# A change to a kernel

A Trainium2 kernel in Tile. Each change is traced through the code before it is run; then its result is given, and at the end why.

## The inputs

From the reference program:

~~~python
kernel_name = 'mk_gnn_ffn_d1_gnn_r8_d2da37'
~~~

The reference program's inputs, by name, type and shape:

~~~text
x: float32 [6250, 256]
src: int32 [200000]
dst: int32 [200000]
L0_gnn_W1: float32 [256, 256]
L0_gnn_b1: float32 [256]
L0_gnn_W2: float32 [256, 256]
L0_gnn_b2: float32 [256]
L0_gnn_W3: float32 [256, 256]
L0_gnn_b3: float32 [256]
L0_ffn_attention_mask: float32 [8, 1, 1, 512]
L0_ffn_wr: float32 [256, 1]
L0_ffn_br: float32 [1]
L0_ffn_w1: float32 [256, 1024]
L0_ffn_b1: float32 [1024]
L0_ffn_w2: float32 [1024, 256]
L0_ffn_b2: float32 [256]
~~~

## The kernel

This version passes the check below. Parts that the changes do not touch are left out, as marked.

~~~python
from contextlib import ExitStack
from math import ceil, sqrt
import concourse.bass as bass
import concourse.tile as tile
from concourse import mybir
from concourse.bass import ds
from concourse._compat import with_exitstack
FP = mybir.dt.float32
FR = mybir.dt.float32r
F16 = mybir.dt.float16
BF = mybir.dt.bfloat16
I32 = mybir.dt.int32
U16 = mybir.dt.uint16
AF = mybir.ActivationFunctionType
AX = mybir.AxisListType
OP = mybir.AluOpType
PSUM = bass.MemoryType.PSUM
DRAM = bass.MemoryType.DRAM
P = 128
# ... lines 20 to 25 left out
NT = (N + P - 1) // P
NP = NT * P
# ... lines 28 to 37 left out
RC = 200
RN = E // RC
K = 12
WMAX = 4
# ... lines 42 to 47 left out
BANK = 512
# ... lines 49 to 51 left out
def windows():
    banks = []
    for t in range(DENSE):
        n = P
        best = None
        for width in (4, 3, 2):
            made = []
            for d in range(0, n, width):
                w = min(width, n - d)
                a = t * P + d
                made.append((a, w, chunks_of(a, a + w)))
# ... lines 63 to 66 left out
        per = BANK // (NT * width)
        banks.append([made[i : i + per] for i in range(0, len(made), per)])
    return banks
BANKS = windows()
# ... lines 71 to 75 left out
SD = ceil(len(SLOTS) / P)
CHUNKS = [(t, k, n) for t in range(DENSE, NT) for n in [chunks_of(t * P, t * P + P)] for k in range(n)]
SC = SD + ceil(len(CHUNKS) / P)
SLOTS += [None] * (SD * P - len(SLOTS)) + [(t * P, P, k) for t, k, _ in CHUNKS]
SLOTS += [None] * (SC * P - len(SLOTS))
TILES = [[slot[0] // P for slot in SLOTS[c : c + P] if slot] for c in range(0, SC * P, P)]
SPAN = max(max(t) - min(t) for t in TILES) + 1
TILE0 = [min(min(t), NT - SPAN) for t in TILES]
WIDTHS = sorted({bank[0][1] for t in BANKS for bank in t}) + [P]
# ... lines 85 to 104 left out
):
    nc = tc.nc
    keep = ctx.enter_context(tc.tile_pool(name="keep", bufs=1))
    dram = ctx.enter_context(tc.tile_pool(name="c_dram", bufs=1, space=DRAM))
    work = ctx.enter_context(tc.tile_pool(name="c_work", bufs=2))
    small = ctx.enter_context(tc.tile_pool(name="c_small", bufs=4))
    ps_t = ctx.enter_context(tc.tile_pool(name="c_ps_t", bufs=2, space=PSUM))
    rows = dram.tile([NP, 2 * D + 1], FP, name="c_rows")
    counts = dram.tile([DENSE, P, NT * P], F16, name="counts")
# ... lines 114 to 118 left out
    b1p = build.enter_context(tc.tile_pool(name="b1p", bufs=1))
    codes = b1p.tile([P, 2, SD * P], F16, name="codes")
    hots = ExitStack()
    b2p = hots.enter_context(tc.tile_pool(name="b2p", bufs=2))
    f3p = hots.enter_context(tc.tile_pool(name="f3p", bufs=2))
    raws = ExitStack()
    raw = raws.enter_context(tc.tile_pool(name="raw", bufs=1)).tile([P, NT, D], FP, name="raw")
    at = b1p.tile([P, SC], I32, name="at")
    plan_sb = b1p.tile([P, 3 + SPAN, SC], FP, name="plan_sb")
    front = ExitStack()
    f1p = front.enter_context(tc.tile_pool(name="f1p", bufs=1, side="right"))
    f2p = front.enter_context(tc.tile_pool(name="f2p", bufs=2, side="right"))
    f4p = front.enter_context(tc.tile_pool(name="f4p", bufs=8, side="right"))
    ps_f = front.enter_context(tc.tile_pool(name="ps_f", bufs=2, space=PSUM))
    ps_x = front.enter_context(tc.tile_pool(name="ps_x", bufs=4, space=PSUM))
    ordered = {mybir.EngineType.PE, mybir.EngineType.Activation, mybir.EngineType.DVE, mybir.EngineType.Pool}
    guard = ExitStack()
    guard.enter_context(tc.manual_schedule(engines=ordered))
    XG = 7
    dst_rows = dst.rearrange("(r c) -> r c", c=RC)
    HP = 125
    HC = RN // HP
    head_i = f1p.tile([HP, HC], I32, name="head_i")
    with nc.allow_non_contiguous_dma(reason="the first of each row"):
        nc.sync.dma_start(head_i, dst_rows[:, 0:1].rearrange("(j p) one -> p (j one)", p=HP))
    def load_x(a):
        xt = f2p.tile([P, XG, D], FP, name="c_xt", bufs=3)
        full = XG if a + XG < NT else XG - 1
        nc.sync.dma_start(xt[:, :full, :], x[a * P : (a + full) * P, :].rearrange("(t p) d -> p t d", p=P))
        if full < XG:
            nc.vector.memset(xt[96:, full, :], 0.0)
            nc.sync.dma_start(xt[:LAST, full, :], x[(NT - 1) * P :, :])
        return xt
    xts = {a: load_x(a) for a in (0, XG)}
    diff_i = keep.tile([P, P], I32, name="c_diff_i")
    nc.gpsimd.iota(diff_i, pattern=[[1, P]], base=0, channel_multiplier=-1)
    up_i = keep.tile([P, P], I32, name="up_i")
    nc.gpsimd.iota(up_i, pattern=[[1, P]], base=0, channel_multiplier=0)
    node_i = keep.tile([P, NT], I32, name="c_node_i")
    nc.gpsimd.iota(node_i, pattern=[[P, NT]], base=0, channel_multiplier=1)
    up_w = b1p.tile([P, NT * WMAX, 2], F16, name="up_w")
    up_l = b1p.tile([P, P, 2], F16, name="up_l")
    nc.gpsimd.iota(up_w, pattern=[[1, NT * WMAX], [0, 2]], base=1, channel_multiplier=0, allow_small_or_imprecise_dtypes=True)
    nc.gpsimd.iota(up_l, pattern=[[1, P], [0, 2]], base=0, channel_multiplier=0, allow_small_or_imprecise_dtypes=True)
    ones = keep.tile([P, P], FP, name="ones")
    nc.vector.memset(ones, 1.0)
    for name, past in (("dst", NOWHERE), ("src", 0)):
        p_end = small.tile([P, 1], I32, name=f"past_{name}")
        nc.vector.memset(p_end, past)
        nc.sync.dma_start(ends[name][E:, :], p_end)
    for name, t_in in (("dst", dst), ("src", src)):
        nc.sync.dma_start(ends[name][:E, 0].rearrange("(a b) -> a b", a=16), t_in.rearrange("(a b) -> a b", a=16))
    ident = keep.tile([P, P], FP, name="c_ident")
    nc.vector.tensor_scalar(ident, diff_i, 0.0, None, op0=OP.is_equal)
    above = keep.tile([P, P], FP, name="c_above")
    nc.vector.tensor_scalar(above, diff_i, 0.0, None, op0=OP.is_gt)
    upto_here = f1p.tile([P, P], FP, name="upto_here")
    nc.vector.tensor_scalar(upto_here, diff_i, 0.0, None, op0=OP.is_ge)
    up_f = keep.tile([P, P], FP, name="up_f")
    nc.vector.tensor_copy(up_f, up_i)
    node_f = keep.tile([P, NT], FP, name="node_f")
    nc.vector.tensor_copy(node_f, node_i)
    after_f = f1p.tile([P, NT], FP, name="after_f")
    nc.vector.tensor_scalar(after_f, node_i, 1.0, None, op0=OP.add)
    up1 = f1p.tile([P, P], FP, name="up1")
    nc.vector.tensor_scalar(up1, diff_i, 1.0, None, op0=OP.is_equal)
    last = f1p.tile([P, P], FP, name="last")
    nc.vector.tensor_scalar(last, diff_i, float(1 - P), None, op0=OP.is_equal)
    ident_h = keep.tile([P, P], F16, name="c_ident_h")
    nc.vector.tensor_copy(ident_h, ident)
    ident_r = keep.tile([P, P], FR, name="c_ident_r")
    nc.vector.tensor_copy(ident_r, ident)
    up_h = keep.tile([P, P], F16, name="up_h")
    nc.vector.tensor_scalar(up_h, up_i, 1.0, None, op0=OP.add)
    digits = keep.tile([P, len(DIGITS), DMAX], I32, name="digits")
    for i, (shift, n) in enumerate(DIGITS):
        nc.vector.tensor_scalar(digits[:, i, :n], up_i[:, 1 : n + 1], shift, None, op0=OP.logical_shift_left)
    wg_sb = {}
    bg_sb = {}
    def load_w(i, pool, queue):
        wg_sb[i] = pool.tile([P, KD, D], FP, name=f"c_wg{i}", bufs=1)
        queue.dma_start(wg_sb[i], w_g[i].rearrange("(k p) f -> p k f", p=P))
    def load_b(i, pool, queue):
        bg_sb[i] = pool.tile([P, D], FP, name=f"c_bg{i}", bufs=1)
        queue.dma_start(bg_sb[i], b_g[i][None, :].to_broadcast([P, D]))
    load_w(0, f1p, nc.scalar)
# ... lines 205 to 211 stand in the diff
    key = keep.tile([P, NT], FP, name="key")
    nc.vector.memset(key, LOWEST)
    deg = keep.tile([P, NT], FP, name="c_deg")
    dinv = keep.tile([P, NT], FP, name="c_dinv")
    source = keep.tile([P, (SC - SD) * P], I32, name="source")
    local = keep.tile([P, (SC - SD) * P], F16, name="local")
    bad = keep.tile([P, 2 + len(WIDTHS)], FP, name="bad")
    nc.vector.memset(bad, 0.0)
    def rsqrt(r, v, n):
        nc.scalar.activation(r, v, AF.Sqrt)
        refine(r, v, n)
    def refine(r, v, n):
        nc.vector.reciprocal(r, r)
        e = small.tile([P, NT], FP, name="c_newton")[:, :n]
        nc.vector.tensor_mul(e, r, r)
        nc.vector.tensor_mul(e, e, v)
        nc.vector.tensor_scalar(e, e, -0.5, 1.5, op0=OP.mult, op1=OP.add)
        nc.vector.tensor_mul(r, r, e)
    def turn(z):
        pt = ps_t.tile([P, 2, D], FP, name="c_pt")
        for k in range(KD):
            nc.tensor.transpose(pt[:, 0, k * P : (k + 1) * P], z[:, k * P : (k + 1) * P], ident)
        return pt
    def columns(pt, func):
        zt = work.tile([P, KD, P], FP, name="c_zt")
        nc.scalar.activation(zt, pt[:, 0, :].rearrange("p (k d) -> p k d", k=KD), func)
        return zt
    def times(pt, zt, w_sb):
        for k in range(KD):
            nc.tensor.matmul(pt[:, 1, :], zt[:, k, :], w_sb[:, k, :], start=(k == 0), stop=(k == KD - 1))
        return pt[:, 1, :]
    halves_i = f1p.tile([HP, 2, HC], I32, name="halves_i")
    nc.vector.tensor_scalar(halves_i[:, 0, :], head_i, P - 1, None, op0=OP.bitwise_and)
    nc.vector.tensor_scalar(halves_i[:, 1, :], head_i, 7, None, op0=OP.logical_shift_right)
    halves_f = f1p.tile([HP, 2, HC], FP, name="halves_f")
    nc.vector.tensor_copy(halves_f, halves_i)
    hot_h = []
    for i, n in ((0, P), (1, NT)):
        made = f1p.tile([HP, HC, n], BF, name=f"hot_h{i}")
        nc.vector.tensor_tensor(
            made, up_f[:HP, None, :n].to_broadcast([HP, HC, n]), halves_f[:, i, :, None].to_broadcast([HP, HC, n]), op=OP.is_equal
        )
        hot_h.append(made)
    ps_h = ps_f.tile([P, NT], FP, name="ps_f")
    for j in range(HC):
        nc.tensor.matmul(ps_h, hot_h[0][:, j, :], hot_h[1][:, j, :], start=(j == 0), stop=(j == HC - 1))
    here = f1p.tile([P, NT], FP, name="heads_here")
    nc.vector.tensor_copy(here, ps_h)
    ps_l = ps_f.tile([P, 2, NT], FP, name="ps_f")
    nc.tensor.matmul(ps_l[:, 0, :], upto_here, here, start=True, stop=True)
    nc.tensor.matmul(ps_l[:, 1, :], ones, here, start=True, stop=True)
    of_tile = f1p.tile([P, NT], FP, name="of_tile")
    nc.vector.tensor_copy(of_tile, ps_l[:, 1, :])
    c1 = f1p.tile([P, NT], FP, name="c1")
    nc.vector.tensor_tensor_scan(c1, ones[:, :NT], of_tile, 0.0, op0=OP.mult, op1=OP.add)
    nc.vector.tensor_sub(c1, c1, of_tile)
    nc.vector.tensor_add(c1, c1, ps_l[:, 0, :])
    nc.vector.tensor_scalar(c1, c1, -1.0, 0.0, op0=OP.add, op1=OP.max)
    r_i = f1p.tile([P, NT], I32, name="r_i")
    nc.vector.tensor_copy(r_i, c1)
    c2 = f1p.tile([P, NT], FP, name="c2")
    def fetch_rows(a):
        found = []
        for c in range(a, a + XG):
            row = f4p.tile([P, RC], I32, name="row")
            nc.gpsimd.indirect_dma_start(
                out=row, out_offset=None, in_=dst_rows,
                in_offset=bass.IndirectOffsetOnAxis(ap=r_i[:, c : c + 1], axis=0),
            )
            found.append(row)
        return found
    def seek(c, row):
        junk = f2p.tile([P, RC], BF, name="junk_r")
        nc.vector.tensor_scalar(
            junk, row.bitcast(U16)[:, ::2], after_f[:, c : c + 1], None,
            op0=OP.is_lt, op1=OP.add, accum_out=c2[:, c : c + 1],
        )
    mvs = {}
    def spread_of(t):
        a, j = t // XG * XG, t % XG
        if j == 0:
            mvs[a] = small.tile([P, XG, 2], FP, name="c_mv7")
        st = small.tile([P, 6], FP, name="c_bn")
        nc.vector.bn_stats(st, xts[a][:, j, :])
        nc.vector.bn_aggr(mvs[a][:, j, :], st)
    def roots(a):
        var = small.tile([P, XG], FP, name="c_var7")
        nc.vector.tensor_scalar(var, mvs[a][:, :, 1], EPS, None, op0=OP.add)
        rstd = small.tile([P, XG], FP, name="c_rstd7")
        nc.scalar.activation(rstd, var, AF.Sqrt)
        return var, rstd
    def scales(a, var, rstd):
        refine(rstd, var, XG)
        off = small.tile([P, XG], FP, name="c_off7")
        nc.vector.scalar_tensor_tensor(off, mvs[a][:, :, 0], -1.0, rstd, op0=OP.mult, op1=OP.mult)
        return rstd, off
    def in_order(i):
        OC = 400
        SR = E // (4 * OC)
        here = f2p.tile([P, OC], I32, name="here")[:SR, :]
        then = f2p.tile([P, OC], I32, name="then")[:SR, :]
        a = i * SR * OC
        nc.sync.dma_start(here, dst[a : a + SR * OC].rearrange("(p c) -> p c", p=SR))
        nc.sync.dma_start(then, ends["dst"][a + 1 : a + SR * OC + 1, 0].rearrange("(p c) -> p c", p=SR))
        down = f2p.tile([P, OC], BF, name="down")[:SR, :]
        downs = small.tile([P, 1], FP, name="c_downs")[:SR, :]
        nc.vector.tensor_tensor(down, here, then, op=OP.is_gt)
        nc.vector.tensor_reduce(downs, down, axis=AX.X, op=OP.add)
        nc.vector.tensor_add(bad[:SR, 0:1], bad[:SR, 0:1], downs)
    flow = {}
    def normal(t, rstd, off):
        a, j = t // XG * XG, t % XG
        z = f2p.tile([P, D], FP, name="c_z", bufs=4)
        nc.scalar.activation(z, xts[a][:, j, :], AF.Identity, scale=rstd[:, j : j + 1], bias=off[:, j : j + 1])
        pt = ps_x.tile([P, 2, D], FP, name="ps_x")
        for k in range(KD):
            nc.tensor.transpose(pt[:, 0, k * P : (k + 1) * P], z[:, k * P : (k + 1) * P], ident)
        flow[t] = pt
    def product(t):
        if t >= 0:
            times(flow[t], columns(flow[t], AF.Copy), wg_sb[0])
    def stored(t):
        if t >= 0:
            nc.scalar.activation(raw[:, t, :], flow.pop(t)[:, 1, :], AF.Copy)
    for t in range(XG):
        spread_of(t)
    scaled = scales(0, *roots(0))
    for a in range(0, NT, XG):
        found = fetch_rows(a)
        if a + XG < NT:
            for t in range(a + XG, a + 2 * XG):
                spread_of(t)
            root = roots(a + XG)
        for t in range(a, a + XG):
            normal(t, *scaled)
            product(t - 1)
            stored(t - 2)
            seek(t, found[t - a])
            if t == a + 1 and a + 2 * XG < NT:
                xts[a + 2 * XG] = load_x(a + 2 * XG)
        if a + XG < NT:
            scaled = scales(a + XG, *root)
        if 0 < a <= 4 * XG:
            in_order(a // XG - 1)
# ... lines 356 to 396 stand in the diff
    hl = hl_pool.tile([P, NT, 2, D], FR, name="hl")
    lay = ExitStack()
    later = {}
    ps_a = lay.enter_context(tc.tile_pool(name="c_ps_a", bufs=2, space=PSUM))
    steps = []
    behind = []
    def at_start(n, work, *args):
        behind.append((len(steps) + n, 0, work, args))
    def at_end(n, work, *args):
        behind.append((len(steps) + n, 1, work, args))
    def run(end):
        due = [w for w in behind if w[0] <= len(steps) and w[1] == end]
        behind[:] = [w for w in behind if w not in due]
        for _, _, work, args in due:
            work(*args)
    def next_step():
        run(1)
        steps.append(None)
        run(0)
    def finish():
        while behind:
            next_step()
    def onward(layer, t, pa):
        xt = None
        if layer == 2:
            n = P if t < NT - 1 else LAST
            xt = later["2"].tile([P, D], FP, name="c_xt2", bufs=4)
            if n < P:
                nc.vector.memset(xt[96:, :], 0.0)
            nc.sync.dma_start(xt[:n, :], x[t * P : t * P + n, :])
        at_end(1, total, layer, t, pa, xt)
    def total(layer, t, pa, xt):
        z = later["l2"].tile([P, D], FP, name="c_z3", bufs=3)
        nc.vector.scalar_tensor_tensor(z, pa[:, :D], dinv[:, t : t + 1], bg_sb[layer], op0=OP.mult, op1=OP.add)
        nc.vector.scalar_tensor_tensor(z, pa[:, D:], dinv[:, t : t + 1], z, op0=OP.mult, op1=OP.add)
        if layer < 2:
            at_start(2, turned, layer, t, z)
        else:
            residual(t, z, xt)
    def turned(layer, t, z):
        at_end(0, positive, layer, t, turn(z))
    def positive(layer, t, pt):
        at_start(2, multiplied, layer, t, pt, columns(pt, AF.Relu))
    def multiplied(layer, t, pt, zt):
        at_end(0, sent_on, layer, t, times(pt, zt, wg_sb[layer + 1]))
    def sent_on(layer, t, pm):
        h = later["l2"].tile([P, D], FP, name="c_h")
        nc.scalar.activation(h, pm, AF.Copy, scale=dinv[:, t : t + 1])
        nc.scalar.dma_start(sent[layer + 1][t * P : (t + 1) * P, :], h)
    def residual(t, z, xt):
        nc.vector.tensor_add(z, z, xt)
        st = small.tile([P, 6], FP, name="c_bn")
        nc.vector.bn_stats(st, z)
        mv = small.tile([P, 2], FP, name="c_mv")
        nc.vector.bn_aggr(mv, st)
        var = small.tile([P, 1], FP, name="c_var")
        nc.vector.tensor_scalar(var, mv[:, 1:2], EPS, None, op0=OP.add)
        at_end(1, rooted, t, z, mv, var)
    def rooted(t, z, mv, var):
        rstd = small.tile([P, 1], FP, name="c_rstd")
        nc.scalar.activation(rstd, var, AF.Sqrt)
        at_end(1, normalised, t, z, mv, var, rstd)
    def normalised(t, z, mv, var, rstd):
        refine(rstd, var, 1)
        ys = later["2"].tile([P, 2 * D + 1], FP, name="ys")
        more = small.tile([P, 2], FP, name="c_more")
        nc.vector.tensor_scalar(more[:, 0:1], rstd, 1.0, None, op0=OP.add)
        nc.vector.scalar_tensor_tensor(more[:, 1:2], mv[:, 0:1], -1.0, rstd, op0=OP.mult, op1=OP.mult)
        nc.vector.tensor_scalar(ys[:, :D], z, mv[:, 0:1], rstd, op0=OP.subtract, op1=OP.mult)
        junk = later["2"].tile([P, D], FP, name="junk_w")
        weight = small.tile([P, 1], FP, name="c_weight")
        nc.vector.scalar_tensor_tensor(junk, ys[:, :D], 1.0, wr_sb, op0=OP.mult, op1=OP.mult, accum_out=weight)
        nc.vector.tensor_add(ys[:, 2 * D :], weight, br_sb)
        n = P if t < NT - 1 else LAST
# ... lines 471 to 481 left out
    def fetch(layer, b):
# ... lines 483 to 486 left out
        for j in range(min(GB, len(CHUNKS) - b * GB)):
            i = b * GB + j
            out_j = messages[b][:, j].rearrange("p two d -> p (two d)") if layer == 0 else messages[b][:, j, :]
            nc.gpsimd.indirect_dma_start(
                out=out_j, out_offset=None, in_=sent[layer],
                in_offset=bass.IndirectOffsetOnAxis(ap=source[:, i : i + 1], axis=0),
# ... lines 493 to 512 left out
    def add_set(layer, b):
        pick, half = halves.pop(b)
        for j in range(min(GB, len(CHUNKS) - b * GB)):
# ... lines 516 to 518 left out
            nc.tensor.matmul(
                open_sums[t], pick[:, j, :], half[:, j].rearrange("p two d -> p (two d)"), start=(k == 0), stop=False
            )
            if k == of - 1:
                nc.tensor.matmul(
                    open_sums[t], ident_r, hl[:, t].rearrange("p two d -> p (two d)"), start=False, stop=True
# ... lines 525 to 537 left out
    ps_b = hots.enter_context(tc.tile_pool(name="ps_b", bufs=2, space=PSUM))
    later["g"] = hots.enter_context(tc.tile_pool(name="ps_g1", bufs=2, space=PSUM))
    hot = {}
    def one_hot(s):
        n = min(K, SD * P - s)
        assert {s // P, (s + n - 1) // P} <= columns_made
        wide = NT * max(WIDTH[s : s + K])
        made = []
        for up, cols, code, name in ((up_w, wide, codes[:, 0, s : s + n], "hot_w"), (up_l, P, codes[:, 1, s : s + n], "hot_l")):
            rows_k = b2p.tile([P, K // 2, up.shape[1], 2], F16, name=name)
            nc.vector.tensor_tensor(
                rows_k[:, : n // 2, :cols, :],
                up[:, None, :cols, :].to_broadcast([P, n // 2, cols, 2]),
                code.rearrange("p (k two) -> p k two", two=2)[:, :, None, :].to_broadcast([P, n // 2, cols, 2]),
                op=OP.is_equal,
            )
            made.append(rows_k)
        return made
    def count_bank(strip, t, bank, s):
        pb = ps_b.tile([P, BANK], FP, name="ps_b")
        at_c = 0
        for node, width, chunks in bank:
            for c in range(chunks):
                k = s % K
                if k == 0:
                    hot[s] = hot.pop(s, None) or one_hot(s)
                if k == K // 4 and s - k + K < len(WIDTH):
                    hot[s - k + K] = one_hot(s - k + K)
# ... lines 566 to 572 left out
                if k == K - 1:
                    hot.pop(s - K)
# ... lines 575 to 577 left out
        while i < len(bank):
# ... lines 579 to 581 left out
            nc.scalar.activation(
                strip[:, :, d0 : d0 + n * width].rearrange("p h (a j) -> p h a j", j=width),
# ... lines 584 to 589 left out
    def counted(strip, t):
        if MOST[t] * P >= EXACT:
            top = small.tile([P, 1], FP, name="top")
            large = max(a - t * P + w for bank in BANKS[t] for a, w, n in bank if n * P >= EXACT)
            nc.vector.tensor_reduce(top, strip[:, :, :large], axis=AX.XY, op=OP.max)
            nc.vector.tensor_scalar(top, top, float(EXACT), None, op0=OP.is_ge)
            nc.vector.tensor_add(bad[:, 1:2], bad[:, 1:2], top)
        nc.vector.tensor_add(strip[:, t, :], strip[:, t, :], ident_h)
        nc.sync.dma_start(counts[t], strip.rearrange("p h d -> p (h d)"))
    def piece_of(layer, counts_7, i):
        piece = later["l3"].tile([P, PIECE, P], FR, name="piece")
        if layer is None or i not in CASTS[layer]:
# ... lines 602 to 605 left out
    def add_up(pa, piece, i, parts, sources=range(NT // PIECE)):
        for j in parts:
            q = i * PIECE + j
            nc.tensor.matmul(
                pa, piece[:, j, :], hl[:, q].rearrange("p two d -> p (two d)"),
# ... lines 611 to 618 left out
    def prepare(layer, now, n, order, cast):
        made = ready(layer, now, now["due"][n + 1]) if n >= LATE[layer > 0] - 5 else []
        if n + AHEAD < len(order):
            cast(n + AHEAD)
        for m in made:
            if m:
                rest(*m)
    def take(a):
        got = {}
        for name in ("dst", "src"):
            got[name] = f3p.tile([P, P], I32, name=f"got_{name}")
            nc.gpsimd.indirect_dma_start(
                out=got[name], out_offset=None, in_=ends[name],
                in_offset=bass.IndirectOffsetOnAxis(ap=at[:, a : a + 1], axis=0),
            )
        return got
    def codes_of(a, got):
        base, width = plan_sb[:, 0, a : a + 1], plan_sb[:, 2, a : a + 1]
        both = f3p.tile([P, 2, P], FP, name="both", bufs=1)
        j1 = f3p.tile([P, P], FP, name="j1", bufs=1)
        nc.vector.tensor_scalar(j1, got["dst"], base, None, op0=OP.subtract)
        if a >= SD:
            nc.vector.tensor_copy(both[:, 1, :], got["src"])
            nc.vector.scalar_tensor_tensor(both[:, 0, :], j1, width, j1, op0=OP.is_le, op1=OP.mult)
        else:
            code = f3p.tile([P, P], FP, name="code", bufs=1)
            hi_i = f3p.tile([P, P], I32, name="hi_i", bufs=1)
            nc.vector.tensor_scalar(hi_i, got["src"], 7, None, op0=OP.logical_shift_right)
            nc.vector.scalar_tensor_tensor(both[:, 1, :], hi_i, float(-P), got["src"], op0=OP.mult, op1=OP.add)
            nc.vector.scalar_tensor_tensor(code, hi_i, width, j1, op0=OP.mult, op1=OP.add)
            nc.vector.scalar_tensor_tensor(j1, j1, width, j1, op0=OP.is_le, op1=OP.mult)
            nc.vector.tensor_scalar(hi_i, j1, 0.0, None, op0=OP.is_gt)
            nc.vector.tensor_mul(both[:, 0, :], code, hi_i)
        return both
    def flipped(a, both, bank=None):
        pt = ps_t.tile([P, 2, D], FP, name="c_pt")[:, 0, :] if bank is None else bank
        pt = pt.rearrange("p (two q) -> p two q", two=2)
        for k in range(2):
            nc.tensor.transpose(pt[:, k, :], both[:, k, :], ident)
        if bank is None:
            at_end(0, column, a, pt)
        else:
            column(a, pt)
    columns_made = set()
    def column(a, pt):
        columns_made.add(a)
        if a < SD:
            nc.scalar.activation(codes[:, :, a * P : (a + 1) * P], pt, AF.Copy)
        else:
            g = slice((a - SD) * P, (a - SD + 1) * P)
            nc.scalar.activation(local[:, g], pt[:, 0, :], AF.Copy)
            nc.scalar.activation(source[:, g], pt[:, 1, :], AF.Copy)
    def send_x(i):
        for t in range(i * XG, (i + 1) * XG):
            nc.scalar.activation(hl[:, t, 0, :], raw[:, t, :], AF.Copy, scale=dinv[:, t : t + 1])
            nc.vector.scalar_tensor_tensor(
                hl[:, t, 1, :], raw[:, t, :], dinv[:, t : t + 1], hl[:, t, 0, :].bitcast(FP), op0=OP.mult, op1=OP.subtract
            )
        nc.sync.dma_start(
            sent[0][i * XG * P : (i + 1) * XG * P, :].bitcast(FP).rearrange("(t p) d -> p t d", p=P),
            hl[:, i * XG : (i + 1) * XG].rearrange("p t two d -> p t (two d)").bitcast(FP),
        )
    now = {"fetched": 0, "halved": 0, "added": 0}
    strips = {}
    pieces = {}
    s = 0
    order = [(t, i) for t in TILES_BY for i in range(NS)]
    place = {}
    for t, u in zip(TILES_BY, TILES_BY[1:]):
        m = len(BANKS[u])
        for i in range(NS - AHEAD):
            place[t, i] = BANKS[u][m * i // (NS - AHEAD) : m * (i + 1) // (NS - AHEAD)]
    now["due"] = pace(len(order) - 2 * NS, LATE[0]) + [SETS] * 2 * NS
    def cast(n):
# ... lines 693 to 700 stand in the diff
            flipped(a, both, ps_b.tile([P, BANK], FP, name="ps_b")[:, : 2 * P])
        flips.clear()
    def next_column():
        nonlocal last_take
        if taken:
            a, got = taken.pop(0)
            flips.append((a, codes_of(a, got)))
            if last_take < len(columns_by):
                taken.append((columns_by[last_take], take(columns_by[last_take])))
# ... lines 710 to 719 stand in the diff
        s = count_bank(strips[first_tile], first_tile, bank, s)
        if k % 4 == 1 and k // 4 + 2 < NT // XG:
            send_x(k // 4 + 2)
    counted(strips[first_tile], first_tile)
    for k in range(2 + (len(BANKS[first_tile]) + 2) // 4, NT // XG):
        send_x(k)
    raws.close()
    later["l2"] = lay.enter_context(tc.tile_pool(name="l2p", bufs=2, side="right"))
    later["l3"] = lay.enter_context(tc.tile_pool(name="l3p", bufs=3, side="right"))
    firsts = ExitStack()
    later["2"] = firsts.enter_context(tc.tile_pool(name="firsts", bufs=2, side="right"))
    by_turn = [f3p, later["2"]]
    load_b(0, later["2"], nc.sync)
    load_w(1, later["2"], nc.sync)
    for n in range(AHEAD):
        cast(n)
    for n, (t, i) in enumerate(order):
        prepare(0, now, n, order, cast)
        flip()
        if taken and (taken[0][0] >= SD or (taken[0][0] - 2) * P <= s):
            next_column()
        if i == 0:
            pa = new_sums()
            u = TILES_BY[n // NS + 1] if n + NS < len(order) else None
            if u is not None:
                strips[u] = by_turn[(n // NS + 1) % 2].tile([P, NT, P], F16, name="strip", bufs=1)
        banks = place.get((t, i), [])
        m = max(1, len(banks))
        for k in range(m):
            if banks:
                s = count_bank(strips[u], u, banks[k], s)
            add_up(pa, pieces[n], i, range(PIECE * k // m, PIECE * (k + 1) // m))
        gathered(0, now, now["due"][n])
        if banks and i == NS - AHEAD - 1:
            counted(strips[u], u)
        pieces.pop(n)
        if i == NS - 1:
            onward(0, t, pa)
            strips.pop(t)
        next_step()
    finish()
    guard.close()
    firsts.close()
    hots.close()
    later["2"] = lay.enter_context(tc.tile_pool(name="later2", bufs=2))
    later["g"] = lay.enter_context(tc.tile_pool(name="ps_g2", bufs=2, space=PSUM))
    l8p = lay.enter_context(tc.tile_pool(name="l8p", bufs=8))
    w2p = lay.enter_context(tc.tile_pool(name="w2p", bufs=1))
    load_b(1, w2p, nc.sync)
    load_w(2, w2p, nc.sync)
    load_b(2, w2p, nc.sync)
    wr_sb = w2p.tile([P, D], FP, name="c_wr")
    nc.sync.dma_start(wr_sb, wr.rearrange("d o -> o d").to_broadcast([P, D]))
    def load(t, i):
        whole = l8p.tile([P, PIECE, P], F16, name="whole")
        nc.sync.dma_start(
            whole.rearrange("p h d -> p (h d)"), counts[t][:, i * PIECE * P : (i + 1) * PIECE * P]
        )
        return whole
    with tc.manual_schedule(engines=ordered):
        for layer in (1, 2):
            now = {"fetched": 0, "halved": 0, "added": 0}
            pieces = {}
            sources = SOURCES[layer - 1]
            order = [(t, i) for i in sources for t in range(2)]
            order += [(t, i) for t in range(2, DENSE) for i in range(NS)]
            now["due"] = pace(len(order), LATE[1])
            def arrive(i):
                for q in range(i * PIECE, (i + 1) * PIECE):
                    m = l8p.tile([P, D], FP, name="message")
                    nc.sync.dma_start(m, sent[layer][q * P : (q + 1) * P, :])
                    nc.scalar.activation(hl[:, q, 0, :], m, AF.Copy)
                    nc.vector.tensor_sub(hl[:, q, 1, :], m, hl[:, q, 0, :].bitcast(FP))
# ... lines 793 to 815 left out
    ps_o = ctx.enter_context(tc.tile_pool(name="c_ps_o", bufs=3, space=PSUM))
# ... lines 817 to 829 left out
    with nc.allow_non_contiguous_dma(reason="a small bias, by partition"):
# ... lines 831 to 833 left out
    def totals(part, n):
        ps = ps_o.tile([P, n], FP, name="c_po")
        nc.tensor.matmul(ps, ones, part, start=True, stop=True)
        return ps
    bits = ffn.tile([P, 1], I32, name="bits")
    over = small.tile([P, NT], FP, name="c_over")
    mine = small.tile([P, 1], FP, name="c_mine")
    nc.vector.tensor_scalar(over, key, 0.0, None, op0=OP.is_ge, op1=OP.add, accum_out=mine)
    minus = small.tile([P, 1], I32, name="c_minus")
# ... lines 843 to 845 left out
    for i, (shift, n) in enumerate(DIGITS):
        tried = small.tile([P, DMAX], I32, name="c_tried")[:, :n]
# ... lines 848 to 855 left out
        some = small.tile([P, DMAX], FP, name="c_some")[:, :n]
        nc.vector.tensor_reduce(some, reach, axis=AX.X, op=OP.add)
        enough = small.tile([P, DMAX], FP, name="c_enough")[:, :n]
        digit = small.tile([P, 1], FP, name="c_digit")
        nc.vector.tensor_scalar(enough, totals(some, n), float(TOP), None, op0=OP.is_ge, op1=OP.add, accum_out=digit)
        digit_i = small.tile([P, 1], I32, name="c_digit_i")
# ... lines 862 to 865 left out
    def places(marks, name):
        pl = ps_o.tile([P, NT], FP, name="c_po")
        nc.tensor.matmul(pl, above, marks, start=True, stop=True)
        sums = small.tile([P, NT], FP, name="c_sums")
        nc.vector.tensor_copy(sums, totals(marks, NT))
        upto = small.tile([P, NT], FP, name="c_upto")
        nc.vector.tensor_tensor_scan(upto, ones[:, :NT], sums, 0.0, op0=OP.mult, op1=OP.add)
        place = ffn.tile([P, NT], FP, name=name)
        nc.vector.tensor_sub(place, upto, sums)
# ... lines 875 to 879 left out
    more = small.tile([P, 1], FP, name="c_more")
    nc.vector.tensor_scalar(kept, key, least, None, op0=OP.is_gt, op1=OP.add, accum_out=more)
    left = small.tile([P, 1], FP, name="c_left")
    nc.vector.tensor_scalar(left, totals(more, 1), -1.0, float(TOP), op0=OP.mult, op1=OP.add)
    first = places(equal, "eq_place")
    nc.vector.tensor_scalar(first, first, left, None, op0=OP.is_lt)
    nc.vector.tensor_mul(first, first, equal)
    nc.vector.tensor_add(kept, kept, first)
    place = places(kept, "place")
    far = small.tile([P, NT], FP, name="c_far")
    nc.vector.tensor_scalar(far, kept, -FAR, FAR, op0=OP.mult, op1=OP.add)
# ... lines 891 to 902 left out
    nc.vector.tensor_tensor(node2[:, 0], hot, tile_of, op=OP.mult)
    nc.vector.tensor_scalar(node2[:, 1], hot, node_f[:, 0:1], None, op0=OP.mult)
    ps_p = ps_o.tile([P, 2, TC], FP, name="c_po")
    for a in range(0, NT, PIECE):
        row = ffn4.tile([P, PIECE, P // 2, 2], BF, name="pick_row", bufs=2)
        nc.vector.tensor_tensor(
            row,
            up_b.rearrange("p (c two) -> p c two", two=2)[:, None, :, :].to_broadcast([P, PIECE, P // 2, 2]),
# ... lines 911 to 913 left out
        for j in range(PIECE):
            t = a + j
            nc.tensor.matmul(
                ps_p, row[:, j].rearrange("p c two -> p (c two)"), node2[:, :, :, t], start=(t == 0), stop=(t == NT - 1)
# ... lines 918 to 920 left out
    nc.vector.scalar_tensor_tensor(picked, ps_p[:, 0, :], float(P), picked, op0=OP.mult, op1=OP.add)
    past = ffn.tile([P, TC], FP, name="past")
    nc.vector.tensor_scalar(past, node_f[:, :TC], float(TOP), float(N), op0=OP.is_ge, op1=OP.mult)
# ... lines 924 to 930 left out
    for g, n in enumerate(groups):
# ... lines 932 to 934 left out
        for j in range(n):
            ysg = ffn4.tile([P, 2 * D + 1], FP, name="ysg", bufs=8)
            nc.gpsimd.indirect_dma_start(
# ... lines 938 to 940 left out
                in_offset=bass.IndirectOffsetOnAxis(ap=pick[:, a + j : a + j + 1], axis=0),
            )
            got.append(ysg)
# ... lines 944 to 956 left out
        for j in range(n):
# ... lines 958 to 964 left out
            nc.vector.scalar_tensor_tensor(
                o, o, got[j][:, 2 * D :], got[j][:, D : 2 * D], op0=OP.mult, op1=OP.add
            )
            s = nc.gpsimd.indirect_dma_start(
                out=out,
                out_offset=bass.IndirectOffsetOnAxis(ap=pick[:, a + j : a + j + 1], axis=0),
# ... lines 971 to 978 left out
    nc.vector.tensor_reduce(against, bad, axis=AX.X, op=OP.add)
    nc.vector.tensor_scalar(flag, totals(against, 1)[:1, :], 0.0, None, op0=OP.is_gt)
# ... lines 981 to 1004 left out
):
    nc = tc.nc
    consts = ctx.enter_context(tc.tile_pool(name="consts", bufs=1))
# ... lines 1008 to 1010 left out
    small = ctx.enter_context(tc.tile_pool(name="small", bufs=4))
# ... lines 1012 to 1015 left out
    slots = dram.tile([NSLOT, 2], I32, name="slots")
# ... lines 1017 to 1035 left out
    above = consts.tile([P, P], FP, name="above")
    nc.vector.tensor_scalar(above, diff_i, 0.0, None, op0=OP.is_gt)
    upto = consts.tile([P, P], FP, name="upto")
    nc.vector.tensor_scalar(upto, diff_i, 0.0, None, op0=OP.is_ge)
    before = consts.tile([P, P], FP, name="before")
    nc.vector.tensor_scalar(before, diff_i, 0.0, None, op0=OP.is_lt)
# ... lines 1042 to 1047 left out
    sp = sort.enter_context(tc.tile_pool(name="sort", bufs=1))
# ... lines 1049 to 1060 left out
    for i in range(3):
        w_sb = consts.tile([P, KD, D], FP, name=f"wg{i}")
        nc.sync.dma_start(w_sb, w_g[i].rearrange("(k p) f -> p k f", p=P))
        wg_sb.append(w_sb)
        b_sb = consts.tile([P, D], FP, name=f"bg{i}")
        nc.sync.dma_start(b_sb, b_g[i][None, :].to_broadcast([P, D]))
        bg_sb.append(b_sb)
# ... lines 1068 to 1081 left out
    nc.sync.dma_start(slots.rearrange("(p k) two -> p (k two)", p=P), fill.rearrange("p k two -> p (k two)"))
    mine = sp.tile([P, NT], FP, name="mine")
    for t in range(NT):
        m = sp2.tile([P, EC], BF, name="mask")
        nc.vector.tensor_scalar(m, t_b, float(t), None, op0=OP.is_equal, op1=OP.add, accum_out=mine[:, t : t + 1])
    ps_pre = ps_m.tile([P, NT], FP, name="ps_m")
    nc.tensor.matmul(ps_pre, above, mine, start=True, stop=True)
# ... lines 1089 to 1098 left out
    nc.vector.tensor_tensor_scan(gend, ones[:, :NT], ng, 0.0, op0=OP.mult, op1=OP.add)
    first = sp.tile([P, NT], FP, name="first")
    nc.vector.tensor_sub(first, gend, ng)
    nc.vector.scalar_tensor_tensor(first, first, float(GE), pre, op0=OP.mult, op1=OP.add)
    nc.vector.tensor_scalar(first, first, -1.0, None, op0=OP.add)
# ... lines 1104 to 1111 left out
    nc.tensor.matmul(ps_end[:NT, :], upto[:NT, :NT], col[:NT, :], start=True, stop=True)
# ... lines 1113 to 1124 left out
    for t in range(NT):
# ... lines 1126 to 1128 left out
        nc.vector.tensor_tensor_scan(run, ones_e, m, first[:, t : t + 1], op0=OP.mult, op1=OP.add)
# ... lines 1130 to 1133 left out
    nc.vector.scalar_tensor_tensor(dst_i, dst_i, float(NCH), t_i, op0=OP.mult, op1=OP.add)
    for c in range(EC):
        s = nc.gpsimd.indirect_dma_start(
            out=slots,
            out_offset=bass.IndirectOffsetOnAxis(ap=dst_i[:, c : c + 1], axis=0),
# ... lines 1139 to 1143 left out
        tc.declare_no_dep(s.ins, group="slots", reason="each edge has a row of its own")
# ... lines 1145 to 1165 left out
    def rsqrt(r, v, n):
        nc.scalar.activation(r, v, AF.Sqrt)
        nc.vector.reciprocal(r, r)
        e = small.tile([P, NT], FP, name="newton")[:, :n]
        nc.vector.tensor_mul(e, r, r)
        nc.vector.tensor_mul(e, e, v)
        nc.vector.tensor_scalar(e, e, -0.5, 1.5, op0=OP.mult, op1=OP.add)
        nc.vector.tensor_mul(r, r, e)
    deg = consts.tile([P, NT], FP, name="deg")
    nc.vector.tensor_scalar(deg, ps_deg, 1.0, None, op0=OP.add)
    dinv = consts.tile([P, NT], FP, name="dinv")
    rsqrt(dinv, deg, NT)
    def stats(mv, rstd):
        for t in range(NT):
            st = small.tile([P, 6], FP, name="bn")
            nc.vector.bn_stats(st, h[:, t, :])
            nc.vector.bn_aggr(mv[:, t, :], st)
        var = small.tile([P, NT], FP, name="var")
# ... lines 1184 to 1192 left out
    slot = gp.tile([P, NCH, 2], I32, name="slot")
    nc.sync.dma_start(slot.rearrange("p k two -> p (k two)"), slots.rearrange("(p k) two -> p (k two)", p=P))
# ... lines 1195 to 1203 left out
    for layer in range(3):
        for t in range(NT):
            z = work.tile([P, D], FP, name="z")
            if layer == 0:
                nc.vector.tensor_scalar(
                    z, h[:, t, :], mv1[:, t, 0:1], rstd1[:, t : t + 1], op0=OP.subtract, op1=OP.mult
                )
            else:
                nc.vector.scalar_tensor_tensor(
                    z, h[:, t, :], dinv[:, t : t + 1], bg_sb[layer - 1], op0=OP.mult, op1=OP.add
# ... lines 1214 to 1221 left out
        with tc.manual_schedule(engines={mybir.EngineType.DVE}):
            sums = {}
            for g in range(NG + LAG):
                if g < NG:
                    msg = gp8.tile([P, GC, D], FP, name="msg")
                    for j in range(GC):
                        nc.gpsimd.indirect_dma_start(
# ... lines 1229 to 1231 left out
                            in_offset=bass.IndirectOffsetOnAxis(ap=slot[:, g * GC + j, 0:1], axis=0),
# ... lines 1233 to 1252 left out
    rk2 = ranks.enter_context(tc.tile_pool(name="ranks2", bufs=2))
# ... lines 1254 to 1258 left out
    with nc.allow_non_contiguous_dma(reason="a small bias, by partition"):
# ... lines 1260 to 1266 left out
    for t in range(NT):
# ... lines 1268 to 1272 left out
        nc.vector.scalar_tensor_tensor(
            h[:, t, :], h[:, t, :], dinv[:, t : t + 1], bg_sb[2], op0=OP.mult, op1=OP.add
# ... lines 1275 to 1280 left out
    for t in range(NT):
        n = P if t < NT - 1 else LAST
        ys = ffn4.tile([P, 2, D], FP, name="ys")
        nc.vector.tensor_scalar(
            ys[:, 0, :], h[:, t, :], mv2[:, t, 0:1], rstd2[:, t : t + 1], op0=OP.subtract, op1=OP.mult
        )
        junk = rk2.tile([P, D], FP, name="junk")
        nc.vector.scalar_tensor_tensor(
            junk, ys[:, 0, :], 1.0, wr_sb, op0=OP.mult, op1=OP.mult, accum_out=weight[:, t : t + 1]
# ... lines 1290 to 1299 left out
    line = rk.tile([P, NT, P], FP, name="line")
# ... lines 1301 to 1309 left out
    for t in range(NT):
        at = key[:, t : t + 1]
        over = rk2.tile([P, NP], BF, name="over")
        if t:
            nc.vector.tensor_scalar(
                over[:, : t * P], line2[:, : t * P], at, None,
                op0=OP.is_ge, op1=OP.add, accum_out=higher[:, 0, t : t + 1],
            )
        nc.vector.tensor_scalar(
            over[:, t * P :], line2[:, t * P :], at, None,
            op0=OP.is_gt, op1=OP.add, accum_out=higher[:, 1, t : t + 1],
        )
        same = rk2.tile([P, P], FP, name="same")
        nc.vector.scalar_tensor_tensor(
            same, line[:, t, :], at, before, op0=OP.is_equal, op1=OP.mult, accum_out=higher[:, 2, t : t + 1]
# ... lines 1325 to 1329 left out
    nc.vector.tensor_scalar(late, rank, float(TOP), FAR, op0=OP.is_ge, op1=OP.mult)
# ... lines 1331 to 1336 left out
    nc.vector.scalar_tensor_tensor(where, where, float(TC), rank_i, op0=OP.mult, op1=OP.add)
# ... lines 1338 to 1343 left out
    nc.sync.dma_start(picks.rearrange("(p k) two -> p (k two)", p=P), none.rearrange("p k two -> p (k two)"))
    for t in range(NT):
        s = nc.gpsimd.indirect_dma_start(
            out=picks,
            out_offset=bass.IndirectOffsetOnAxis(ap=where[:, t : t + 1], axis=0),
# ... lines 1349 to 1353 left out
        tc.declare_no_dep(s.ins, group="picks", reason="each rank has a row of its own")
        tc.add_to_no_dep_group("picks", s.ins)
    pick = ffn.tile([P, TC, 2], I32, name="pick")
    nc.sync.dma_start(pick.rearrange("p k two -> p (k two)"), picks.rearrange("(p k) two -> p (k two)", p=P))
    ranks.close()
    ffn2 = ctx.enter_context(tc.tile_pool(name="ffn2", bufs=2))
    for a in range(0, TC, 4):
# ... lines 1361 to 1363 left out
        for j in range(n):
            ysg = ffn4.tile([P, 2, D], FP, name="ysg", bufs=8)
            nc.gpsimd.indirect_dma_start(
# ... lines 1367 to 1369 left out
                in_offset=bass.IndirectOffsetOnAxis(ap=pick[:, a + j, 0:1], axis=0),
            )
            got.append(ysg)
# ... lines 1373 to 1385 left out
        for j in range(n):
# ... lines 1387 to 1393 left out
            nc.vector.scalar_tensor_tensor(
                o, o, pick[:, a + j, 1:2].bitcast(FP), got[j][:, 1, :], op0=OP.mult, op1=OP.add
            )
            s = nc.gpsimd.indirect_dma_start(
                out=out,
                out_offset=bass.IndirectOffsetOnAxis(ap=pick[:, a + j, 0:1], axis=0),
# ... lines 1400 to 1408 left out
def kernel(**inputs):
# ... lines 1410 to 1414 left out
    plan = np.zeros((3 + SPAN, SC * P), np.float32)
    plan[1, :] = E
    rows_of = np.full(SC * P, P, np.float16)
    for s, slot in enumerate(SLOTS):
# ... lines 1419 to 1423 left out
    plan = plan.reshape(3 + SPAN, SC, P).transpose(2, 0, 1)
    fits = np.full((P, len(WIDTHS), P + NT), 2.0 * E, np.float32)
    fits[:, :, :P] = 0
    for t in range(NT):
        made = [w for bank in BANKS[t] for w in bank] if t < DENSE else [(t * P, P, chunks_of(t * P, t * P + P))]
        i = WIDTHS.index(made[0][1])
        for a, w, n in made:
            fits[a % P // WIDTHS[i], i, P + t] = n * P
    for i, w in enumerate(WIDTHS):
# ... lines 1433 to 1441 left out
    with tile.TileContext(nc) as tc:
        edges = (aps["x"], aps["src"], aps["dst"])
        rest = (g[:3], g[3:], *(aps[n] for n in _F), out)
        with tc.tile_pool(name="flags", bufs=1) as pool:
# ... lines 1446 to 1452 left out
~~~

## The check

Each version is built for the chip and then run in the instruction-level simulator with its race detector on. The run must end, and the outputs must be finite and agree with the reference within bounds. A version can fail by a data race, a semaphore race, a deadlock, NaN or inf, wrong values, a read of memory that it has not written, or a refusal by the build. The simulator fills memory that was never written with NaN and refuses most reads of bytes that still belong to an earlier tile. Tile gives a tile its slot at its first write; tiles of one tag take their slots in the order in which the code first writes them, while other ready work may be reordered; a deadlock over slots is found when the kernel is built.

## Change 1, to the kernel above

~~~diff
--- before.py
+++ after.py
@@ -205,7 +205,13 @@
     row_sb = f1p.tile([P, SC * P], F16, name="row_sb")
     nc.scalar.dma_start(row_sb, rows_of[None, :].to_broadcast([P, SC * P]))
     nc.scalar.dma_start(plan_sb, plan)
-    fits_sb = f1p.tile([P, len(WIDTHS), P + NT], FP, name="fits_sb")
+    lent = b2p.tile([P, K // 2, NT * WMAX, 2], F16, name="hot_w").rearrange("p k w two -> p (k w two)").bitcast(FP)
+    lent_to = 0
+    def lend(n):
+        nonlocal lent_to
+        lent_to += n
+        return lent[:, lent_to - n : lent_to]
+    fits_sb = lend(len(WIDTHS) * (P + NT)).rearrange("p (w n) -> p w n", n=P + NT)
     nc.scalar.dma_start(fits_sb, fits)
     br_sb = keep.tile([P, 1], FP, name="c_br")
     nc.scalar.dma_start(br_sb, br[None, :].to_broadcast([P, 1]))
@@ -356,41 +362,44 @@
     product(NT - 1)
     stored(NT - 2)
     stored(NT - 1)
-    spread = f1p.tile([P, SC * P], FP, name="spread")
+    lent_too = f3p.tile([P, NT, P], F16, name="strip", bufs=1).rearrange("p h d -> p (h d)").bitcast(FP)
+    spread = lent_too[:, : SC * P]
+    own_all, overs = lent_too[:, SC * P : SC * P + SC * SPAN], lent_too[:, SC * P + SC * SPAN :]
     nc.vector.tensor_scalar(spread, row_sb, node_f[:, 0:1], None, op0=OP.is_equal)
-    upto = f1p.tile([P, NT + 1], FP, name="upto")
+    upto = lend(NT + 1)
     nc.vector.memset(upto[:, 0:1], 0.0)
     nc.vector.scalar_tensor_tensor(upto[:, 1:], c1, float(RC), c2, op0=OP.mult, op1=OP.add)
     ps_d = ps_f.tile([P, NT], FP, name="ps_f")
     nc.tensor.matmul(ps_d, up1, upto[:, 1:], start=True, stop=False)
     nc.tensor.matmul(ps_d, last, upto[:, :NT], start=False, stop=True)
-    first = f1p.tile([P, NT], FP, name="first")
+    first = lend(NT)
     nc.vector.tensor_copy(first, ps_d)
-    begin = f1p.tile([P, SC], FP, name="begin")
-    def begins(a, b):
+    begin = lend(SC)
+    def begins(a, b, ps):
+        ps = ps.rearrange("p (c s) -> p c s", s=SPAN)
         for c in range(a, b):
             t0 = TILE0[c]
-            ps_s = ps_f.tile([P, SPAN], FP, name="ps_f")
-            nc.tensor.matmul(ps_s, spread[:, c * P : (c + 1) * P], first[:, t0 : t0 + SPAN], start=True, stop=True)
-            junk = small.tile([P, SPAN], FP, name="junk_s")
-            nc.vector.scalar_tensor_tensor(
-                junk, ps_s, 1.0, plan_sb[:, 3:, c], op0=OP.mult, op1=OP.mult, accum_out=begin[:, c : c + 1]
-            )
+            nc.tensor.matmul(
+                ps[:, c - a, :], spread[:, c * P : (c + 1) * P], first[:, t0 : t0 + SPAN], start=True, stop=True
+            )
+        own = own_all[:, a * SPAN : b * SPAN].rearrange("p (c s) -> p c s", s=SPAN)
+        nc.vector.tensor_mul(own, ps, plan_sb[:, 3:, a:b].rearrange("p s c -> p c s"))
+        nc.vector.tensor_reduce(begin[:, a:b], own, axis=AX.X, op=OP.add)
         nc.vector.tensor_add(begin[:, a:b], begin[:, a:b], plan_sb[:, 1, a:b])
         nc.vector.tensor_scalar(begin[:, a:b], begin[:, a:b], float(E), None, op0=OP.min)
         nc.vector.tensor_copy(at[:, a:b], begin[:, a:b])
-    begins(0, 1)
+    def fitting(ps):
+        ps = ps.rearrange("p (w n) -> p w n", n=NT)
+        for i in range(len(WIDTHS)):
+            nc.tensor.matmul(ps[:, i, :], fits_sb[:, i, :P], deg, start=True, stop=True)
+        over = overs[:, : len(WIDTHS) * NT].rearrange("p (w n) -> p w n", n=NT)
+        nc.vector.tensor_tensor(over, ps, fits_sb[:, :, P:], op=OP.is_gt)
+        nc.vector.tensor_reduce(bad[:, 2:], over, axis=AX.X, op=OP.add)
+    begins(0, 1, ps_f.tile([P, SPAN], FP, name="ps_f"))
     nc.vector.tensor_sub(deg, upto[:, 1:], first)
-    whole_deg = f1p.tile([P, NT], FP, name="whole_deg")
+    whole_deg = lend(NT)
     nc.vector.tensor_scalar(whole_deg, deg, 1.0, 1.0, op0=OP.add, op1=OP.max)
     rsqrt(dinv, whole_deg, NT)
-    begins(1, SC)
-    for i in range(len(WIDTHS)):
-        ps_w = ps_f.tile([P, NT], FP, name="ps_f")
-        nc.tensor.matmul(ps_w, fits_sb[:, i, :P], deg, start=True, stop=True)
-        over = small.tile([P, NT], FP, name="c_over")
-        nc.vector.tensor_tensor(over, ps_w, fits_sb[:, i, P:], op=OP.is_gt)
-        nc.vector.tensor_reduce(bad[:, 2 + i : 3 + i], over, axis=AX.X, op=OP.add)
     front.close()
     gnn = ExitStack()
     hl_pool = gnn.enter_context(tc.tile_pool(name="gnn1", bufs=1, side="right"))
@@ -693,8 +702,8 @@
         t, i = order[n]
         pieces[n] = piece_of(0 if n < len(order) - 2 * NS else None, strips[t][:, i * PIECE : (i + 1) * PIECE, :], i)
     columns_by = [0] + list(range(SD, SC)) + list(range(1, SD))
-    taken = [(columns_by[0], take(columns_by[0])), (columns_by[1], take(columns_by[1]))]
-    last_take = 2
+    taken = [(columns_by[0], take(columns_by[0]))]
+    last_take = 1
     flips = []
     def flip():
         for a, both in flips:
@@ -710,10 +719,14 @@
                 last_take += 1
     first_tile = TILES_BY[0]
     send_x(0)
+    begins(1, SC, ps_b.tile([P, BANK], FP, name="ps_b")[:, : (SC - 1) * SPAN])
     next_column()
     flip()
     next_step()
+    taken += [(a, take(a)) for a in columns_by[1:3]]
+    last_take = 3
     send_x(1)
+    fitting(ps_b.tile([P, BANK], FP, name="ps_b")[:, : len(WIDTHS) * NT])
     strips[first_tile] = f3p.tile([P, NT, P], F16, name="strip", bufs=1)
     next_column()
     for k, bank in enumerate(BANKS[first_tile]):
~~~

### Trace

1. The diff, hunk by hunk.
   - `fits_sb` moves from `f1p` into `lent`, a `hot_w` tile of `b2p` (2 slots), viewed as fp32.
   - `spread`, the new `own_all` and `overs` sit in `lent_too`, a `strip` tile of `f3p` (`bufs=1`). `upto`, `first`, `begin` and `whole_deg` come from `lend`.
   - `begins` takes a PSUM tile and does one multiply and one reduce for a range of columns. `fitting` replaces the loop over widths. Both later calls move after `front.close()` and use `ps_b`.
   - `taken` starts with one take and `last_take = 1`.
   - After the first `next_column()`, `flip()` and `next_step()`, `taken += [(a, take(a)) for a in columns_by[1:3]]` runs and `last_take` becomes 3.

2. Sizes. `xt[96:]` is zeroed before `xt[:LAST]` is loaded, and NT is stepped by XG = 7. `NT = (N + P - 1) // P` gives NT = 49 for the 6250 rows of x; only the definition of N is left out. For 49, `hot_w` holds 6·196·2 = 2352 halves, or 1176 fp32. The loans are at most 4·177 + 50 + 49 + SC + 49 = 856 + SC, which fits. `strip` holds 49·64 = 3136 fp32 against SC·(128 + SPAN) + 196. The values of SC and SPAN rest on left-out lines, so this sum cannot be formed.

3. Does a later `hot_w` or `strip` tile overwrite live loans? The first `one_hot` takes the second slot of `hot_w`. The next needs the slot of `lent`, whose last reader is `fitting`, written earlier in the code. `strips[first_tile]` is first written by `nc.scalar.activation(strip...`, after `fitting` has read `overs`. Release follows all accessors, so both waits point at earlier work. Closed.

4. Initialisation of the loans. `fits_sb` is written by the DMA on the scalar queue. `upto[:, 0:1]` has the memset and `upto[:, 1:]` the fused operation. `first` is copied from `ps_d`. `begin[:, a:b]` is written by the reduce before the add reads it. `over` and `own` are written whole. `bad[:, 2:]` has `len(WIDTHS)` columns, equal to the reduce output. No unwritten read appears here.

5. PSUM. In `begins`, each matmul has `start=True, stop=True` on its own SPAN columns of one bank. The Trainium skill's PSUM page states that a first matmul clears bits in the whole bank, not data. Nothing accumulates across these groups, so the earlier columns survive. `tensor_mul(own, ps, plan_sb...)` has one PSUM input, which is legal on VectorE. The same holds for `over`.

6. Order of `at`. `take(0)` reads `at[:, 0:1]`, written by `begins(0, 1, ...)`. Columns 1 to SC-1 are written by `begins(1, SC, ...)` before the first `next_column()`, so any take inside that call reads written indices. Closed.

7. Count of takes, by hand. Before: two takes outstanding, `last_take = 2`, and every `next_column` pops one, emits its `codes_of`, then takes one. At most two are outstanding and `got_dst` and `got_src` have two slots.
   After the change, with c0 = 0, c1 = `columns_by[1]`:
   - start: `taken = [c0]`, slot A.
   - first `next_column`: pops c0, emits `codes_of(c0)`; `last_take` 1 is below the length, so `take(c1)` is appended into slot B and `last_take` becomes 2.
   - `taken += columns_by[1:3]`: takes c1 again (slot A, free after `codes_of(c0)`) and c2 (slot B). `taken = [c1, c1, c2]`, three outstanding.
   - second `next_column`: pops c1, emits its codes, takes c3 into slot A, and again three are outstanding.

8. Does the doubled c1 give wrong values? `column(c1)` runs twice with the same indices and writes the same `local` and `source` entries (or the same codes). `columns_made` is a set. The values are the same. The only effect is that later columns come one call later, which could touch `assert ... <= columns_made`; the margin depends on omitted constants.

9. Are three outstanding takes in two slots satisfiable? The take of c2 needs slot B, held by the first c1, whose only reader is `codes_of(c1)` in the second `next_column`. DVE work before it is `send_x(1)`, `fitting` and the codes; none of these needs later Pool work. So Pool waits and then proceeds. Around the start there is no cycle.

10. The steady state. After each `next_column`, the newest `take` on Pool waits for the `codes_of` of the oldest outstanding column, which is emitted only in the next `next_column`. Pool, DVE, PE and Activation are all in `ordered`, so they run in code order. Everything Pool issues between two `next_column` calls sits behind that blocked take.

11. What does Pool issue there? `fetch` issues `nc.gpsimd.indirect_dma_start` into `messages[b]`, one per chunk. `add_set` then multiplies `half`, made from those messages, and `prepare` calls `ready` from `n >= LATE[0] - 5`.

12. How far apart are two `next_column` calls? For columns at or above SD, one per step of `order`. For columns 1 to SD-1 the condition is `(taken[0][0] - 2) * P <= s`. For column 5, s must reach 384. The counter s grows only through `count_bank`, a few slots per step, so many steps pass between calls.
    Middle trip: outstanding [5, 6, 7] with s = 300. `take(7)` on Pool waits for `codes_of(5)`. A `fetch` traced at this point is behind it. If a halving on DVE or an `add_set` on PE that needs this fetch is traced before s reaches 384, DVE or PE stops. `codes_of(5)` is behind it on DVE directly, or needs nothing from PE but is behind DVE work that does. The cycle is Pool take → DVE codes → DVE halving → Pool gather.
    With two outstanding, as before, every take followed the codes that freed its slot, and this cycle did not exist.

13. When does the window end? The last take, of SD-1, is blocked until `codes_of(SD-3)`, at s ≥ (SD-5)·128. Only if all gathers begin after that does the cycle stay open. `LATE[0]`, `pace` and the `SLOTS` behind SD are left out. The gathers are paced over the order up to its last 2·NS entries and start at a point named by `LATE[0]`, so overlap with the counting is probable but not shown.

14. Weighing. Loans, PSUM banks and initialisation close. The fault found is the extra take: c1 is taken twice and three `got` tiles share two slots under in-order engines. The values survive the duplicate. The wait does not, once message gathers interleave with the s-gated columns. The forecast is a deadlock over slots found at the build. A pass remains possible if the gathers begin late enough, and a size or assert refusal is the smaller alternative.

Verdict before the run: it deadlocks (chance of passing: 37 in 100).

### Result

The version deadlocked.

~~~text
DeadlockException: Deadlock detected!
Tile got_dst_1838 (needed by I-1841, InstDMACopy from kernel.py::639) is waiting for a slot of tag 'got_dst' (without tag= or offset=, a tile's tag is its name) of pool 'f3p' (bufs=2); all of that tag's slots are held by got_dst_1735, got_dst_1787.
Tile pick_sel_2101 (needed by I-2102, InstTensorTensor from kernel.py::507) is waiting for a slot of tag 'pick_sel' (without tag= or offset=, a tile's tag is its name) of pool 'l3p' (bufs=2); all of that tag's slots are held by pick_sel_2069, pick_sel_2080.
If the tiles on a line above must be live at the same time, raise bufs= for their tag or give some of them another tag.
  line 1455, in kernel: with tile.TileContext(nc) as tc:
~~~

## Trying a fix

Steps 7 and 12 found it. `got_dst_1838` is a third outstanding take; `got_dst_1735` and `got_dst_1787` hold both `f3p` slots. `pick_sel_2101` likely waits on sums whose gathers stand behind that take. The repair must drop the second take of `columns_by[1]`, restoring two outstanding.

~~~diff
--- before.py
+++ after.py
@@ -724,5 +724,5 @@
     flip()
     next_step()
-    taken += [(a, take(a)) for a in columns_by[1:3]]
+    taken += [(a, take(a)) for a in columns_by[2:3]]
     last_take = 3
     send_x(1)
~~~

The first `next_column()` already takes `columns_by[1]`, so the list now adds only `columns_by[2]`, and `last_take = 3` is exact. Its slot was freed by the codes of column 0, and every later take follows the codes that free its slot. Two are outstanding, as in the passing version. A second fault in the lent tiles could still show, since the deadlock came before any values were compared; the earlier steps that checked the loans make that less likely. Chance of passing: 87 in 100.

The patched version passed the check.

The run confirms that the slot wait is gone and that the loans, the shared PSUM banks and the moved calls pass together; none was tested alone, and the patched version was not run on a chip. The patch cures the fault and gives up only the repeated gathers, codes and flip of `columns_by[1]`. Raising `bufs` of the two `got` tags to 3 would be another place, at more SBUF and with the duplicate kept. The `pick_sel` link remains a guess at left-out lines.

## Why change 1 failed

Two slots per tag allow two outstanding takes, and engines in `ordered` keep code order. A take written before the `codes_of` that frees its slot holds up Pool. That alone is only a wait, as in step 9. It becomes a deadlock when those codes, or work ahead of them on DVE, need, directly or through another engine, something that Pool issues behind the take. The rule comes from the code and the message. Before the change two takes primed the list, and every `next_column()` emitted its codes before taking again.

On a chip. The build stops while the instructions are being ordered, so no program exists and nothing reaches a chip.

The trace in hindsight. The forecast was right. Step 7 decided it by its count, and steps 9 and 10 add why the newest take waits; these three hold.

Steps 2, 12 and 13 rested on left-out lines or a guess: NT = 49, the growth of s, and when the gathers begin. The result makes the doubt in step 13 small: Pool's blocked take and the message work likely do meet. The "Only if" of step 13 is too strict: a gather behind the blocked take closes the cycle only when something ahead of the next codes needs it, as step 12 has it. Step 12 guessed the DVE stop at a halving; the message puts a wait at `pick_sel`, which is made in left-out lines, so it neither confirms that guess nor refutes it. The trace named no second certain fault; the patched version keeps the loans and `ps_b` tiles of steps 3 to 5.

To carry over. When a change moves the priming of a software queue past a call that itself pops and refills it, recount the outstanding entries after each line and compare them with the `bufs` of the tag, then ask which later instruction on an in-order engine frees the slot, and whether anything it waits for stands behind the blocked entry.
